# Query-feature pipeline of the linear-attention stage split from two-bank pairs into single-bank units, with its semaphore counts

A Trainium2 kernel in raw Bass, reviewed for correctness before it was run.

## The reference

~~~python
import numpy as np
import jax
import jax.numpy as jnp
def _softmax(x, axis=-1):
    return jax.nn.softmax(x, axis=axis)
def _gelu(x):
    return jax.nn.gelu(x, approximate=True)
def _silu(x):
    return jax.nn.silu(x)
def _sigmoid(x):
    return jax.nn.sigmoid(x)
def _layernorm(x, axis=-1, eps=1e-05):
    m = jnp.mean(x, axis=axis, keepdims=True)
    v = jnp.var(x, axis=axis, keepdims=True)
    return (x - m) / jnp.sqrt(v + eps)
def _scatter_add(tgt, idx, src, axis=0):
    return tgt.at[idx].add(src)
def _segment_sum(src, seg, n):
    return jax.ops.segment_sum(src, seg, n)
kernel_name = 'mk_hybrid_d1_jaxref_r8_bfaee2'
def setup_inputs(seed: int=0):
    np.random.seed(seed)
    _w = jnp.asarray
    def _L0_attn_a_setup():
        import jax, jax.numpy as jnp
        import numpy as np
        B, S, HID, NH = (8, 512, 128, 16)
        D = HID // NH
        LN_EPS = 1e-05
        def _l2norm(a):
            n = jnp.sqrt(jnp.sum(a * a, axis=-1, keepdims=True))
            return a / jnp.maximum(n, 1e-12)
        key = jax.random.key(seed)
        ks = jax.random.split(key, 8)
        s = 0.02
        x = jax.random.normal(ks[0], (B, S, HID), jnp.float32)
        Wq = jax.random.normal(ks[1], (HID, NH * D), jnp.float32) * s
        Wk = jax.random.normal(ks[2], (HID, NH * D), jnp.float32) * s
        Wv = jax.random.normal(ks[3], (HID, NH * D), jnp.float32) * s
        Wbeta = jax.random.normal(ks[4], (HID, NH), jnp.float32) * s
        Wg = jax.random.normal(ks[5], (HID, NH * D), jnp.float32) * s
        Wout = jax.random.normal(ks[6], (NH * D, HID), jnp.float32) * s
        ln_g = jnp.ones((NH * D,), jnp.float32)
        ln_b = jnp.zeros((NH * D,), jnp.float32)
        return {'x': x, 'Wq': Wq, 'Wk': Wk, 'Wv': Wv, 'Wbeta': Wbeta, 'Wg': Wg, 'Wout': Wout, 'ln_g': ln_g, 'ln_b': ln_b}
    _L0_attn_a_in = _L0_attn_a_setup()
    def _L0_attn_b_setup():
        import jax, jax.numpy as jnp
        import numpy as np
        B, N, D = (4, 512, 128)
        H, F = (16, 128)
        HD = D // H
        key = jax.random.key(seed)
        k1, k2, k3, k4, k5 = jax.random.split(key, 5)
        x = jax.random.normal(k1, (B, N, D), dtype=jnp.float32)
        W_qkv = jax.random.normal(k2, (3 * D, D), dtype=jnp.float32) * np.sqrt(2.0 / D)
        proj = jax.random.normal(k3, (H, HD, F), dtype=jnp.float32) / np.sqrt(HD)
        W_out = jax.random.normal(k4, (D, D), dtype=jnp.float32) * np.sqrt(2.0 / D)
        b_out = jnp.zeros((D,), dtype=jnp.float32)
        return {'x': x, 'W_qkv': W_qkv, 'proj': proj, 'W_out': W_out, 'b_out': b_out}
    _L0_attn_b_in = _L0_attn_b_setup()
    def _L0_ffn_setup():
        import jax, jax.numpy as jnp
        import numpy as np
        import math
        N_EXP = 8
        TOP_K = 2
        CAPACITY_FACTOR = 1.25
        def _capacity(num_tokens):
            cap = math.floor(TOP_K * CAPACITY_FACTOR * num_tokens / N_EXP)
            cap += cap % 2
            return int(cap)
        key = jax.random.key(seed)
        k1, k2, k3, k4 = jax.random.split(key, 4)
        B, C, d = (4, 128, 128)
        x = jax.random.normal(k1, (B, C, d), dtype=jnp.float32)
        w_g = jax.random.normal(k2, (d, N_EXP), dtype=jnp.float32) * 0.02
        c_fc = jax.random.normal(k3, (N_EXP, d, 4 * d), dtype=jnp.float32) * 0.02
        c_proj = jax.random.normal(k4, (N_EXP, 4 * d, d), dtype=jnp.float32) * 0.02
        return {'x': x, 'w_g': w_g, 'c_fc': c_fc, 'c_proj': c_proj}
    _L0_ffn_in = _L0_ffn_setup()
    _d = {'L0_attn_a_x': _L0_attn_a_in['x'], 'L0_attn_a_Wq': _L0_attn_a_in['Wq'], 'L0_attn_a_Wk': _L0_attn_a_in['Wk'], 'L0_attn_a_Wv': _L0_attn_a_in['Wv'], 'L0_attn_a_Wbeta': _L0_attn_a_in['Wbeta'], 'L0_attn_a_Wg': _L0_attn_a_in['Wg'], 'L0_attn_a_Wout': _L0_attn_a_in['Wout'], 'L0_attn_a_ln_g': _L0_attn_a_in['ln_g'], 'L0_attn_a_ln_b': _L0_attn_a_in['ln_b'], 'L0_attn_b_W_qkv': _L0_attn_b_in['W_qkv'], 'L0_attn_b_proj': _L0_attn_b_in['proj'], 'L0_attn_b_W_out': _L0_attn_b_in['W_out'], 'L0_attn_b_b_out': _L0_attn_b_in['b_out'], 'L0_ffn_w_g': _L0_ffn_in['w_g'], 'L0_ffn_c_fc': _L0_ffn_in['c_fc'], 'L0_ffn_c_proj': _L0_ffn_in['c_proj']}
    _x0 = _d['L0_attn_a_x']
    _d['L0_attn_a_x'] = jax.random.normal(jax.random.fold_in(jax.random.key(seed), 1), (1, 2048, 128), dtype=_x0.dtype)
    del _x0
    return _d
def reference(L0_attn_a_x, L0_attn_a_Wq, L0_attn_a_Wk, L0_attn_a_Wv, L0_attn_a_Wbeta, L0_attn_a_Wg, L0_attn_a_Wout, L0_attn_a_ln_g, L0_attn_a_ln_b, L0_attn_b_W_qkv, L0_attn_b_proj, L0_attn_b_W_out, L0_attn_b_b_out, L0_ffn_w_g, L0_ffn_c_fc, L0_ffn_c_proj):
    def _L0_attn_a_ref(x, Wq, Wk, Wv, Wbeta, Wg, Wout, ln_g, ln_b):
        import jax, jax.numpy as jnp
        import numpy as np
        B, S, HID, NH = (8, 512, 128, 16)
        D = HID // NH
        LN_EPS = 1e-05
        def _l2norm(a):
            n = jnp.sqrt(jnp.sum(a * a, axis=-1, keepdims=True))
            return a / jnp.maximum(n, 1e-12)
        b, s, _ = x.shape
        nh = Wbeta.shape[1]
        d = Wq.shape[1] // nh
        q = _l2norm((x @ Wq).reshape(b, s, nh, d))
        k = _l2norm((x @ Wk).reshape(b, s, nh, d))
        v = (x @ Wv).reshape(b, s, nh, d)
        beta = jax.nn.sigmoid(x @ Wbeta)
        qT = jnp.moveaxis(q, 1, 0)
        kT = jnp.moveaxis(k, 1, 0)
        vT = jnp.moveaxis(v, 1, 0)
        bT = jnp.moveaxis(beta, 1, 0)
        state0 = jnp.zeros((b, nh, d, d), x.dtype)
        def step(state, inp):
            qt, kt, vt, bt = inp
            kk = kt[..., :, None] * kt[..., None, :]
            bb = bt[..., None, None]
            state = state * (1.0 - bb * kk) + bb * (vt[..., :, None] * kt[..., None, :])
            out_t = jnp.einsum('bhij,bhj->bhi', state, qt)
            return (state, out_t)
        _, outs = jax.lax.scan(step, state0, (qT, kT, vT, bT))
        out = jnp.moveaxis(outs, 0, 1).reshape(b, s, nh * d)
        mu = jnp.mean(out, axis=-1, keepdims=True)
        var = jnp.mean((out - mu) ** 2, axis=-1, keepdims=True)
        out = (out - mu) / jnp.sqrt(var + LN_EPS) * ln_g + ln_b
        out = out * jax.nn.silu(x @ Wg)
        return out @ Wout
    def _L0_attn_b_ref(x, W_qkv, proj, W_out, b_out):
        import jax, jax.numpy as jnp
        import numpy as np
        B, N, D = (4, 512, 128)
        H, F = (16, 128)
        HD = D // H
        b, n, d = x.shape
        qkv = x @ W_qkv.T
        q, k, v = jnp.split(qkv, 3, axis=-1)
        reshp = lambda t: t.reshape(b, n, H, HD).transpose(0, 2, 1, 3)
        q, k, v = (reshp(q), reshp(k), reshp(v))
        q_p = jax.nn.elu(jnp.einsum('bhnd,hdf->bhnf', q, proj)) + 1.0
        k_p = jax.nn.elu(jnp.einsum('bhnd,hdf->bhnf', k, proj)) + 1.0
        kv = jnp.einsum('bhnf,bhnd->bhfd', k_p, v)
        attn = jnp.einsum('bhnf,bhfd->bhnd', q_p, kv)
        k_sum = k_p.sum(axis=2)
        z = 1.0 / (jnp.einsum('bhnf,bhf->bhn', q_p, k_sum) + 1e-08)
        attn = attn * z[..., None]
        attn = attn.transpose(0, 2, 1, 3).reshape(b, n, d)
        return attn @ W_out.T + b_out
    def _L0_ffn_ref(x, w_g, c_fc, c_proj):
        import jax, jax.numpy as jnp
        import numpy as np
        import math
        N_EXP = 8
        TOP_K = 2
        CAPACITY_FACTOR = 1.25
        def _capacity(num_tokens):
            cap = math.floor(TOP_K * CAPACITY_FACTOR * num_tokens / N_EXP)
            cap += cap % 2
            return int(cap)
        B, C, d = x.shape
        T = B * C
        cap = _capacity(T)
        xt = x.reshape(T, d)
        logits = xt @ w_g
        top_v, top_i = jax.lax.top_k(logits, TOP_K)
        full = jnp.full_like(logits, -jnp.inf)
        full = full.at[jnp.arange(T)[:, None], top_i].set(top_v)
        probs = jax.nn.softmax(full, axis=-1)
        exp_mask = jax.nn.one_hot(top_i, N_EXP, dtype=jnp.int32)
        exp_mask = jnp.transpose(exp_mask, (1, 0, 2))
        exp_rank = jnp.cumsum(exp_mask.reshape(TOP_K * T, N_EXP), axis=0) - 1
        exp_rank = exp_rank.reshape(TOP_K, T, N_EXP)
        exp_mask = exp_mask * (exp_rank < cap).astype(jnp.int32)
        exp_rank = jnp.sum(exp_mask * exp_rank, axis=-1)
        exp_weights = exp_mask.astype(x.dtype) * probs[None]
        rank_oh = jax.nn.one_hot(exp_rank, cap, dtype=x.dtype)
        cb_weight = jnp.einsum('kte,ktc->tec', exp_weights, rank_oh)
        sec_mask = (cb_weight != 0).astype(x.dtype)
        exp_batches = jnp.einsum('tec,td->ecd', sec_mask, xt)
        h = jax.nn.gelu(jnp.einsum('ecd,edf->ecf', exp_batches, c_fc), approximate=False)
        exp_out = jnp.einsum('ecf,efd->ecd', h, c_proj)
        out = cb_weight.reshape(T, N_EXP * cap) @ exp_out.reshape(N_EXP * cap, d)
        return out.reshape(B, C, d)
    x = L0_attn_a_x
    x = x + _L0_attn_a_ref(_layernorm(x, axis=-1), L0_attn_a_Wq, L0_attn_a_Wk, L0_attn_a_Wv, L0_attn_a_Wbeta, L0_attn_a_Wg, L0_attn_a_Wout, L0_attn_a_ln_g, L0_attn_a_ln_b)
    x = x + _L0_ffn_ref(_layernorm(x, axis=-1), L0_ffn_w_g, L0_ffn_c_fc, L0_ffn_c_proj)
    x = x + _L0_attn_b_ref(_layernorm(x, axis=-1), L0_attn_b_W_qkv, L0_attn_b_proj, L0_attn_b_W_out, L0_attn_b_b_out)
    x = x + _L0_ffn_ref(_layernorm(x, axis=-1), L0_ffn_w_g, L0_ffn_c_fc, L0_ffn_c_proj)
    return x
_drawn_inputs = setup_inputs
def setup_inputs(seed=0):
    import zlib
    import numpy as np
    out = dict(_drawn_inputs(seed))
    spreads = {'L0_attn_a_ln_g': (1.0, 0.6), 'L0_attn_a_ln_b': (0.0, 2.0), 'L0_attn_b_b_out': (0.0, 0.1)}
    factors = {'L0_attn_a_Wv': 2.799, 'L0_attn_a_Wbeta': 23.841, 'L0_attn_b_proj': 3.14}
    for name, (base, spread) in spreads.items():
        noise = np.random.default_rng([zlib.crc32(name.encode()), seed]).standard_normal(out[name].shape)
        drawn = base * np.exp(spread * noise) if base else spread * noise
        out[name] = jnp.asarray(drawn.astype(out[name].dtype))
    for name, factor in factors.items():
        out[name] = (out[name] * factor).astype(out[name].dtype)
    return out
~~~

## The kernel before

This version passed the check below.

Parts that the change does not touch are left out, as marked.

~~~python
from contextlib import ExitStack
import concourse.bass as bass
from concourse import mybir
F32 = mybir.dt.float32
F32R = mybir.dt.float32r
BF16 = mybir.dt.bfloat16
I32 = mybir.dt.int32
ALU = mybir.AluOpType
ACT = mybir.ActivationFunctionType
AX_X = mybir.AxisListType.X
P = 128
TOK = 2048
D = 128
NT = TOK // P
H = 16
HD = D // H
EPS = 1e-5
BK = 512
NB = TOK // BK
TB = BK // P
QKVB = 3 * D + H
CH = 1024
NCH = TOK // CH
NE = 8
FF = 4 * D
NF = FF // P
CAP = 640
NS = CAP // P
HALF = CAP // 2
KT = 2 * NT
FAR = 65536.0
NG = 4
GH = H // NG
GR = GH * HD
STK = 3 * GR + 1
F = 128
def program(nc, x, Wq, Wk, Wv, Wbeta, Wg, Wout, ln_g, ln_b, W_qkv, proj, W_out, b_out, w_g, c_fc, c_proj, out,
            stages=4):
    ctx = ExitStack()
    def sb(name, shape, dt=F32, stack=None):
        return (stack or ctx).enter_context(nc.sbuf_tensor(name, shape, dt))
    def sem(name):
        return ctx.enter_context(nc.semaphore(name))
    with ctx:
        ps = ctx.enter_context(nc.psum_tensor("ps", [P, 8, BK], F32))
# ... lines 46 to 69 left out
        slots_x = nc.dram_tensor("slots_x", [NE * CAP, D], F32).ap()
        slots_y = nc.dram_tensor("slots_y", [NE * CAP, D], F32).ap()
# ... lines 72 to 191 left out
        kv_copied, kv_turned, kvl_ready = sem("kv_copied"), sem("kv_turned"), sem("kvl_ready")
        qf_mm, qf_exp, qf_ready, at_mm = (sem(n) for n in ("qf_mm", "qf_exp", "qf_ready", "at_mm"))
        at_ready, at_turned, den_ready, rden_ready, att_ready, att_turned, attT_ready, o2_mm, xres_b = (
            sem(n) for n in ("at_ready", "at_turned", "den_ready", "rden_ready", "att_ready", "att_turned",
                             "attT_ready", "o2_mm", "xres_b"))
        stored = sem("stored")
        N_CONST = 5
        block = ctx.enter_context(nc.Block())
        x_t = x.rearrange("a (t p) d -> p (a t) d", p=P)
        out_t = out.rearrange("a (t p) d -> p (a t) d", p=P)
        flat = lambda ap: ap.rearrange("p a b -> p (a b)")
        @block.sync
        def _(sp):
# ... lines 205 to 222 left out
            def experts(k):
# ... lines 224 to 229 left out
                def load(e, b):
                    sp.dma_start(xe[:, b, :, :].rearrange("p s d -> p (s d)"),
                                 slots_x[bass.ds(e * CAP, CAP), :].rearrange("(p s) d -> p (s d)", s=NS)
                                 ).then_inc(xe_in[b], 16)
                def store(e, b, seq):
                    sp.wait_ge(ye_ready, seq + 1)
                    sp.dma_start(slots_y[bass.ds(e * CAP, CAP), :].rearrange("(p s) d -> p (s d)", s=NS),
                                 ye[:, b, :]).then_inc(ye_out[b], 16)
                for b in range(2):
                    load(b, b)
# ... lines 240 to 248 left out
                experts(0)
            if stages >= 3:
                sp.wait_ge(mixed, NT)
                sp.wait_ge(zeroed, 2)
                for r in range(3):
                    for a_ in range(GH):
                        row = GR * r + HD * a_
                        sp.dma_start(projf[row:row + HD, :, a_ * F:(a_ + 1) * F],
                                     proj.rearrange("(g a) d f -> a d g f", a=GH)[a_]).then_inc(proj_in, 16)
                for n, stk in enumerate((kstk, qstk)):
                    sp.wait_ge(part_ready, NB * (n + 1))
                    sp.wait_ge(partlo_ready, NB * (n + 1))
                    for g in range(NG):
                        for r, part in enumerate((part_hi, part_lo, part_hi)):
                            sp.dma_start(stk[GR * r:GR * (r + 1), g, :].bitcast(F32), part[GR * g:GR * (g + 1), :].bitcast(F32)
                                         ).then_inc(stk_in, 16)
            if stages >= 4:
                experts(1)
            last = {1: (xres_a, NB), 2: (mixed, NT), 3: (xres_b, NB + 1), 4: (mixed, 2 * NT)}[stages]
            sp.wait_ge(*last)
            sp.dma_start(out_t, xres[:]).then_inc(stored, 16)
            sp.wait_ge(stored, 16)
        @block.gpsimd
        def _(pool):
            pool.memset(zero_rows[:], 0.0).then_inc(zeroed, 1)
            for ring, free in ((scan_done, 2), (read_ready, HD), (out_ready, 2), (oT_ready, 2), (krep_used, 1),
                               (update_ready, 1), (h_mm, 2 * NF), (ye_mm, 2), (h_ready, 2), (xeT_ready, 1),
                               (ye_ready, 1), (ye_out[0], 16), (ye_out[1], 16), (qf_ready, 2), (at_mm, 2),
                               (at_ready, 1), (xres_b, 1)):
                pool.sem_inc(ring, free)
            pool.memset(ident[:], 0.0)
            pool.memset(before_bf[:], -1.0)
            pool.memset(sel_f[:], 0.0)
            pool.memset(headsum[:], 1.0)
            pool.memset(ones_bf[:], 1.0)
            pool.memset(ones_row[:], 1.0)
            pool.memset(eps_col[:], EPS)
            pool.memset(first_tile[:], 1.0)
            for e in range(NE):
                pool.memset(expert_base[:, e, :], float(CAP * e))
                pool.memset(low_first[:, :, e], float(NE - e))
            pool.memset(minus_one[:], -1.0).then_inc(const_made, 1)
            pool.wait_ge(const_made, 1)
            pool.affine_select(out=ident[:], in_=ident[:], compare_op=ALU.not_equal, fill=1.0, base=0,
                               pattern=[[-1, P]], channel_multiplier=1).then_inc(const_made, 1)
            pool.affine_select(out=before_bf[:], in_=before_bf[:], compare_op=ALU.is_ge, fill=0.0, base=0,
                               pattern=[[-1, P]], channel_multiplier=1).then_inc(const_made, 1)
            pool.affine_select(out=sel_f[:].rearrange("p i (h j) -> p i h j", j=HD),
                               in_=sel_f[:].rearrange("p i (h j) -> p i h j", j=HD),
                               compare_op=ALU.not_equal, fill=1.0, base=0,
                               pattern=[[-1, HD], [-HD, H], [0, HD]], channel_multiplier=1).then_inc(sel_made, 1)
            pool.affine_select(out=headsum[:], in_=headsum[:], compare_op=ALU.is_ge, fill=0.0, base=0,
                               pattern=[[-HD, 32]], channel_multiplier=1).then_inc(const_made, 1)
            pool.wait_ge(const_made, 4)
            pool.affine_select(out=headsum[:], in_=headsum[:], compare_op=ALU.is_ge, fill=0.0, base=HD - 1,
# ... lines 304 to 311 left out
            def experts(k):
                pool.wait_ge(index_ready, 2 * k + 1)
                pool.wait_ge(slots_clear, 16 * NE)
                for j in range(KT):
                    pool.indirect_dma_start(
                        out=slots_x, out_offset=bass.IndirectOffsetOnAxis(ap=put_at[:, j:j + 1], axis=0),
                        in_=xn[:, j % NT, :], in_offset=None, bounds_check=NE * CAP - 1, oob_is_err=False,
                    ).then_inc(scattered, 16)
                pool.wait_ge(index_ready, 2 * k + 2)
                for b in range(2):
                    pool.wait_ge(ye_out[b], 16 * (NE // 2) * (k + 1) + 16)
                for t in range(NT):
                    for kk in range(2):
                        j = kk * NT + t
                        pool.indirect_dma_start(
                            out=got[:, j, :], out_offset=None, in_=slots_y,
                            in_offset=bass.IndirectOffsetOnAxis(ap=get_at[:, j:j + 1], axis=0),
                        ).then_inc(gathered[t], 16)
            if stages >= 2:
                experts(0)
            if stages >= 3:
# ... lines 333 to 335 left out
                pool.memset(kvl[:], 0.0).then_inc(ones_made, 1)
                for n, stk in enumerate((pstk, kstk, qstk)):
                    pool.wait_ge(ones_made, n + 1)
                    pool.memset(stk[3 * GR:STK, :, :].bitcast(F32), 1.0).then_inc(ones_made, 1)
# ... lines 340 to 342 left out
        def _(act):
            copy = lambda o, i: act.activation(o, i, ACT.Copy)
            def layer_norm(n):
                act.wait_ge(ln_mv, NT * (n + 1))
                act.activation(std[:], mv[:, :, 1], ACT.Sqrt, bias=eps_col[:]).then_inc(ln_std, 1)
            def turned(n):
                for c in range(NB):
                    act.wait_ge(xn_turned, NB * n + c + 1)
                    copy(xnT[:, c * BK:(c + 1) * BK], ps[:, c, :]).then_inc(xnT_ready, 1)
            act.wait_ge(const_made, N_CONST)
            layer_norm(0)
# ... lines 354 to 369 left out
            for c in range(NB):
                for n, dst in enumerate((khi, vhi, qT, bkT)):
                    act.wait_ge(qkv_turned, 4 * c + n + 1)
                    copy(dst[:, c * BK:(c + 1) * BK], ps[:, 4 * (c % 2) + n, :]).then_inc(hi_ready, 1)
            with act.Fori(0, NCH) as c:
                for i in range(HD):
                    act.wait_ge(krep_used, c * HD + i + 2)
                    act.activation(decay[:, i % 2, :], decay[:, i % 2, :], ACT.Identity, scale=-1.0,
                                   bias=1.0).then_inc(decay_ready, 1)
                for ib in range(2):
                    act.wait_ge(out_ready, c * 2 + ib + 3)
                    copy(oT[:, ib, bass.ds(c * CH, CH)],
                         flat(ps[:, 4 + 2 * ib:6 + 2 * ib, :])).then_inc(oT_ready, 1)
            act.wait_ge(read_ready, HD + HD * NCH)
            for c in range(NB):
                act.wait_ge(gate_mm, c + 1)
                act.activation(qT[:, c * BK:(c + 1) * BK], ps[:, 4 + c, :], ACT.Silu).then_inc(gate_ready, 1)
            for c in range(2 * NB):
                act.wait_ge(o_turned, c + 1)
# ... lines 389 to 392 left out
            for c in range(NB):
                act.wait_ge(xn_turned, NB + c + 1)
                act.activation(bkT[:, c * BK:(c + 1) * BK], ps[:, c, :], ACT.Identity, scale=lng[:],
                               bias=lnb[:]).then_inc(nT_ready, 1)
            def experts(k, n):
                layer_norm(n)
# ... lines 399 to 403 left out
                with act.Fori(0, NE // 2) as pair:
                    for b in range(2):
                        e = pair * 2
                        s = k * NE + e + b
                        act.wait_ge(h_mm, s * NF + NF)
                        copy(wfc[:, b, :], flat(cfc_sb[:, bass.ds(e + b, 1), :])).then_inc(wfc_ready, 1)
                        act.wait_ge(xe_turned, s + 1)
                        copy(xeT[:, b, :], flat(ps[:, 0:2, :])[:, 0:CAP]).then_inc(xeT_ready, 1)
                        for f in range(NF):
                            act.wait_ge(h_mm, s * NF + f + 1 + 2 * NF)
# ... lines 414 to 420 left out
            if stages >= 3:
                layer_norm(3)
                turned(3)
                for c in range(NB):
                    act.wait_ge(qkv2_mm, c + 1)
                    if c == 0:
                        act.wait_ge(ones_made, 1)
                    copy(vaug[:, TB * c:TB * c + TB, :, 0:GR],
                         ps[:, 4 + c, :].rearrange("p (t g r) -> p t g r", t=TB, g=NG)).then_inc(v2_ready, 1)
                act.wait_ge(proj_in, 16 * 3 * GH)
                copy(flat(pstk[0:3 * GR, :, :]), flat(projf[:])).then_inc(pstk_ready, 1)
                for n in range(2):
                    if n:
                        act.wait_ge(stk_in, 16 * 3 * NG)
                    for c in range(NB):
                        act.wait_ge(qkv2_mm, NB * (n + 1) + c + 1)
                        copy(part_hi[:, c * BK:(c + 1) * BK], ps[:, 4 * n + c, :]).then_inc(part_ready, 1)
                for s in range(2 * NT):
                    act.wait_ge(kf_mm, s + 1)
                    if s >= 3:
                        act.wait_ge(kf_ready, s - 2)
                    act.activation(expo[:, s % 3, :], flat(ps[:, 2 * (s % 3):2 * (s % 3) + 2, :]), ACT.Exp,
                                   bias=minus_one[:]).then_inc(kf_exp, 1)
                act.wait_ge(kv_mm, 2 * NT)
                for gm in range(2):
                    rows = slice(64 * gm, 64 * gm + GR + 1)
                    copy(kv_sb[rows, :, :], ps[rows, 6:8, :]).then_inc(kv_copied, 1)
                act.wait_ge(kf_ready, 2 * NT)
                def query_exp(c, j):
                    act.wait_ge(qf_mm, c * 8 + j + 1)
                    act.wait_ge(qf_ready, c * 8 + j + 1)
                    act.activation(expo[:, j % 2, :], flat(ps[:, 2 * (j % 2):2 * (j % 2) + 2, :]), ACT.Exp,
                                   bias=minus_one[:]).then_inc(qf_exp, 1)
                def copy_at(c):
                    act.wait_ge(at_mm, c * 8 + 10)
                    copy(flat(at_sb[:]), flat(ps[:, 4:6, :])).then_inc(at_ready, 1)
                def copy_attT(c):
                    act.wait_ge(att_turned, c + 1)
                    copy(attT[:], ps[:, 6, :]).then_inc(attT_ready, 1)
                for j in range(8):
                    query_exp(0, j)
                with act.Fori(1, NB) as c:
                    for j in range(8):
                        query_exp(c, j)
                        if j == 0:
                            copy_at(c - 1)
                        if j == 5:
                            copy_attT(c - 1)
                copy_at(NB - 1)
                copy_attT(NB - 1)
            if stages >= 4:
                experts(1, 4)
        @block.vector
        def _(dve):
            def layer_norm(n, src, dst):
                for t in range(NT):
                    if n == 0 and t % TB == 0:
                        dve.wait_ge(x_in[t // TB], 16)
                    if n == 1 and t % 2 == 0:
                        dve.wait_ge(otok_ready, t // 2 + 1)
# ... lines 481 to 498 left out
            for c in range(NB):
                tt = slice(TB * c, TB * c + TB)
                dve.wait_ge(norm_ready, c + 1)
                dve.tensor_scalar(rnorm[:, tt, :], rnorm[:, tt, :], 1e-12, None, ALU.max).then_inc(rn_clamped, 1)
                dve.wait_ge(rn_clamped, c + 1)
                dve.reciprocal(rnorm[:, tt, :], rnorm[:, tt, :]).then_inc(rn_ready, 1)
# ... lines 505 to 509 left out
            for c in range(NB):
                tt = slice(TB * c, TB * c + TB)
                dve.wait_ge(unit_ready, c + 1)
                dve.tensor_tensor(bk[:, tt, :].rearrange("p t (h d) -> p t h d", d=HD),
# ... lines 514 to 516 left out
            for c in range(NB):
                cc = slice(c * BK, (c + 1) * BK)
                for n, (hi, lo) in enumerate(((khi, klo), (vhi, vlo))):
                    dve.wait_ge(hi_ready, 4 * c + n + 1)
                    dve.tensor_tensor(lo[:, cc], ps[:, 4 * (c % 2) + n, :], hi[:, cc].bitcast(F32),
                                      ALU.subtract).then_inc(lo_ready, 1)
            dve.wait_ge(qkv_turned, 4 * NB)
# ... lines 524 to 545 left out
            for c in range(NB):
                cc = slice(c * BK, (c + 1) * BK)
                dve.wait_ge(nT_ready, c + 1)
                dve.wait_ge(gate_ready, c + 1)
                dve.tensor_tensor(gated[:, cc], bkT[:, cc], qT[:, cc], ALU.mult).then_inc(gated_ready, 1)
            for c in range(NB):
                dve.wait_ge(y_mm, c + 1)
                rows = flat(xres[:, TB * c:TB * c + TB, :])
                dve.tensor_tensor(rows, ps[:, 4 + c, :], rows, ALU.add).then_inc(xres_a, 1)
            def experts(k, n):
# ... lines 556 to 565 left out
                dve.wait_ge(logit_mm, k + 1)
                dve.tensor_copy(flat(lg[:]), ps[:, 4, 0:NT * NE]).then_inc(logit_ready, 1)
                dve.wait_ge(logit_ready, k + 1)
                by_choice = lambda c: chosen[:, :, c * NT:(c + 1) * NT].rearrange("p e t -> p t e")
                wide = lambda ap: ap.unsqueeze(2).broadcast_to((P, NT, NE))
                over_e = lambda t: t[:].rearrange("p e t -> p t e")
                for c, src in enumerate((lg, lg2)):
                    link(dve.tensor_reduce(top[:, c, :], src[:], AX_X, ALU.max))
                    link(dve.tensor_tensor(ranked[:], src[:], wide(top[:, c, :]), ALU.is_equal))
                    link(dve.tensor_tensor(ranked[:], ranked[:], low_first[:], ALU.mult))
                    link(dve.tensor_reduce(best[:, c, :], ranked[:], AX_X, ALU.max))
                    link(dve.tensor_tensor(by_choice(c), ranked[:], wide(best[:, c, :]), ALU.is_equal))
                    if c == 0:
                        link(dve.scalar_tensor_tensor(out=lg2[:], in0=by_choice(0), scalar=-1e30, in1=lg[:],
                                                      op0=ALU.mult, op1=ALU.add))
                dve.tensor_copy(chosen_bf[:], flat(chosen[:])).then_inc(chosen_ready, 1)
                dve.tensor_tensor(gap[:], top[:, 0, :], top[:, 1, :], ALU.subtract).then_inc(gap_ready, 1)
                link(dve.tensor_tensor(table2[:], chosen[:], expert_base[:], ALU.mult))
                link(dve.tensor_reduce(base[:], over_e(table2), AX_X, ALU.add))
                dve.wait_ge(count_mm, k + 1)
                link(dve.tensor_tensor_scan(out=upto[:], data0=flat(first_tile[:]), data1=ps[:, 5, 0:NE * KT],
                                            initial=0.0, op0=ALU.mult, op1=ALU.add))
                link(dve.tensor_tensor(flat(table[:]), ps[:, 5, NE * KT:2 * NE * KT], upto[:], ALU.add))
                link(dve.tensor_tensor(table[:], table[:], chosen[:], ALU.mult))
                link(dve.tensor_reduce(rank[:], over_e(table), AX_X, ALU.add))
# ... lines 591 to 595 left out
                dve.tensor_scalar(get_at[:], slot2[:], FAR, float(NE * CAP - 1), ALU.add,
                                  ALU.min).then_inc(index_ready, 1)
                dve.wait_ge(prob_ready, 2 * k + 2)
                dve.tensor_tensor(weight[:], prob[:], kept[:], ALU.mult).then_inc(weight_ready, 1)
                with dve.Fori(0, NE // 2) as pair:
                    for b in range(2):
                        e = pair * 2
                        s = k * NE + e + b
                        dve.wait_ge(ye_mm, s + 3)
                        dve.wait_ge(ye_out[b], 16 * (NE // 2) * k + e * 8 + 16)
                        dve.tensor_copy(ye[:, b, :], flat(ps[:, 6:8, :])[:, 0:NS * D]).then_inc(ye_ready, 1)
                dve.wait_ge(weight_ready, k + 1)
                def second(t):
# ... lines 609 to 622 left out
            if stages >= 3:
# ... lines 624 to 626 left out
                dve.wait_ge(pstk_ready, 1)
                lo = slice(2 * GR, 3 * GR)
                dve.tensor_tensor(flat(pstk[lo, :, :]), flat(projf[lo, :, :]), flat(pstk[lo, :, :]).bitcast(F32),
                                  ALU.subtract).then_inc(pstklo_ready, 1)
                for n in range(2):
                    if n:
                        dve.wait_ge(stk_in, 16 * 3 * NG)
                    for c in range(NB):
                        cc = slice(c * BK, (c + 1) * BK)
                        dve.wait_ge(part_ready, NB * n + c + 1)
                        dve.tensor_tensor(part_lo[:, cc], ps[:, 4 * n + c, :], part_hi[:, cc].bitcast(F32),
                                          ALU.subtract).then_inc(partlo_ready, 1)
                for s in range(2 * NT):
                    dve.wait_ge(kf_exp, s + 1)
                    if s >= 3:
                        dve.wait_ge(kv_mm, s - 2)
                    dve.scalar_tensor_tensor(out=feat[:, s % 3, :], in0=expo[:, s % 3, :], scalar=1.0,
                                             in1=flat(ps[:, 2 * (s % 3):2 * (s % 3) + 2, :]), op0=ALU.min,
                                             op1=ALU.max).then_inc(kf_ready, 1)
                dve.wait_ge(kv_turned, 1)
                dve.wait_ge(ones_made, 1)
                heads = ps[:, 4:6, :].rearrange("p m (q a c) -> p q m a c", q=2, a=GH)
                kvl_v = kvl[:].rearrange("p (q m a) c -> p q m a c", q=2, m=2)
                for a_ in range(GH):
                    cols = slice(HD * a_, HD * (a_ + 1))
                    dve.tensor_copy(kvl_v[:, :, :, a_, cols], heads[:, :, :, a_, cols]).then_inc(kvl_ready, 1)
                    dve.tensor_copy(kvl_v[:, :, :, a_, GR + a_:GR + a_ + 1],
                                    heads[:, :, :, a_, GR:GR + 1]).then_inc(kvl_ready, 1)
                dve.wait_ge(kv_mm, 2 * NT)
                def query_feat(c, j):
                    dve.wait_ge(qf_exp, c * 8 + j + 1)
                    dve.wait_ge(at_mm, c * 8 + j + 1)
                    dve.scalar_tensor_tensor(out=feat[:, j % 2, :], in0=expo[:, j % 2, :], scalar=1.0,
                                             in1=flat(ps[:, 2 * (j % 2):2 * (j % 2) + 2, :]), op0=ALU.min,
                                             op1=ALU.max).then_inc(qf_ready, 1)
                def divide(c):
                    dve.wait_ge(at_turned, c + 1)
                    by_tok = flat(ps[:, 6:8, :]).rearrange("p (t g r) -> p t g r", t=TB, g=NG)
                    dve.tensor_scalar(den[:].rearrange("p t (g a) -> p t g a", g=NG),
                                      by_tok[:, :, :, GR:GR + GH], 1e-8, None, ALU.add).then_inc(den_ready, 1)
                    dve.wait_ge(den_ready, c + 1)
                    dve.reciprocal(rden[:], den[:]).then_inc(rden_ready, 1)
                    dve.wait_ge(rden_ready, c + 1)
                    for t in range(TB):
                        dve.tensor_tensor(
                            att[:, t, :].rearrange("p (g a d) -> p g a d", g=NG, a=GH),
                            by_tok[:, t, :, 0:GR].rearrange("p g (a d) -> p g a d", a=GH),
                            rden[:, t, :].rearrange("p (g a) -> p g a", g=NG).unsqueeze(3).broadcast_to(
                                (P, NG, GH, HD)), ALU.mult).then_inc(att_ready, 1)
                def add_b(c):
                    dve.wait_ge(o2_mm, c + 1)
                    rows = flat(xres[:, bass.ds(c * TB, TB), :])
                    dve.tensor_tensor(rows, ps[:, 7, :], rows, ALU.add).then_inc(xres_b, 1)
                for j in range(8):
                    query_feat(0, j)
                with dve.Fori(1, NB) as c:
                    for j in range(8):
                        query_feat(c, j)
                        if j == 2:
                            divide(c - 1)
                        if j == 7:
                            add_b(c - 1)
# ... lines 689 to 693 left out
        def _(pe):
            def mm(o, lhsT, rhs, start=True, stop=True, **kw):
                return pe.matmul(o, lhsT, rhs, start=start, stop=stop, **kw)
            def turn(n, base):
# ... lines 698 to 711 left out
            for t in range(NT):
                pe.wait_ge(xnT_ready, t // TB + 1)
                if t >= 4:
                    pe.wait_ge(raw_ready, t - 3)
                mm(ps[:, 4 + t % 4, 0:QKVB], xnT[:, t * P:(t + 1) * P], wall[:]).then_inc(qkv_mm, 1)
            pe.wait_ge(raw_ready, NT)
            for c in range(NB):
# ... lines 719 to 731 left out
            def repeat(c, i, bank, hi, lo, done):
                for h in range(2):
                    cols = bass.ds(c * CH + h * BK, BK)
                    mm(ps[:, bank + h, :], sel[:, i, :], hi[:, cols], stop=False)
                    ins = mm(ps[:, bank + h, :], sel[:, i, :], lo[:, cols], start=False)
                ins.then_inc(done, 1)
            def sum_rows(c, ib):
                pe.wait_ge(read_ready, c * HD + HD + 4 * ib + 4)
                pe.wait_ge(oT_ready, c * 2 + ib + 1)
                for h in range(2):
                    for im in range(4):
                        ins = mm(ps[32 * im:32 * im + 32, 4 + 2 * ib + h, :], headsum[:],
                                 read[:, 4 * ib + im, h * BK:(h + 1) * BK], tile_position=(0, 32 * im))
                ins.then_inc(out_ready, 1)
# ... lines 746 to 755 left out
            for c in range(NB):
                mm(ps[:, 4 + c, :], wgate[:], xnT[:, c * BK:(c + 1) * BK]).then_inc(gate_mm, 1)
            pe.wait_ge(krep_used, HD * NCH + 1)
            pe.wait_ge(update_ready, HD * NCH + 1)
# ... lines 760 to 776 left out
            def experts(k, n):
                turn(n, n)
                pe.wait_ge(ye_ready, k * NE + 1)
                for t in range(NT):
                    pe.wait_ge(xnT_ready, (n - 1 if n < 2 else n - 1) * NB + t // TB + 1)
                    ins = mm(ps[:, 4, t * NE:(t + 1) * NE], xnT[:, t * P:(t + 1) * P], wg_sb[:])
                ins.then_inc(logit_mm, 1)
                pe.wait_ge(chosen_ready, k + 1)
                mm(ps[:, 5, 0:NE * KT], ones_bf[:], chosen_bf[:])
                mm(ps[:, 5, NE * KT:2 * NE * KT], before_bf[:], chosen_bf[:]).then_inc(count_mm, 1)
                pe.wait_ge(cproj_in, 16)
                with pe.Fori(0, NE // 2) as pair:
                    for b in range(2):
# ... lines 790 to 798 left out
                        for f in range(NF):
                            pe.wait_ge(h_ready, s * NF + f + 1)
                            for a_ in range(2):
                                ins = mm(ps[:, 2 + 2 * (f % 2) + a_, 0:HALF], wfc[:, b, f * P:(f + 1) * P],
                                         xeT[:, b, a_ * HALF:(a_ + 1) * HALF])
                            ins.then_inc(h_mm, 1)
                        pe.wait_ge(h_ready, s * NF + NF + 2)
                        pe.wait_ge(ye_ready, s + 1)
                        for i in range(NS):
                            for f in range(NF):
                                ins = mm(ps[:, 6 + i // TB, (i % TB) * P:(i % TB + 1) * P],
                                         hT[:, b, f, i * P:(i + 1) * P], cproj_sb[:, bass.ds(e + b, 1), f, :],
                                         start=f == 0, stop=f == NF - 1)
                        ins.then_inc(ye_mm, 1)
            if stages >= 2:
                experts(0, 2)
            if stages >= 3:
                turn(3, 3)
                for t in range(NT):
                    pe.wait_ge(xnT_ready, 2 * NB + t // TB + 1)
                    ins = mm(ps[:, 4 + t // TB, (t % TB) * P:(t % TB + 1) * P], xnT[:, t * P:(t + 1) * P], wvT[:])
                    if t % TB == TB - 1:
                        ins.then_inc(qkv2_mm, 1)
                for c in range(NB):
                    mm(ps[:, c, :], wkT[:], xnT[:, c * BK:(c + 1) * BK]).then_inc(qkv2_mm, 1)
                for c in range(NB):
                    pe.wait_ge(v2_ready, c + 1)
                    mm(ps[:, 4 + c, :], wqT[:], xnT[:, c * BK:(c + 1) * BK]).then_inc(qkv2_mm, 1)
                def key_features(s):
                    t, gp = divmod(s, 2)
                    if s >= 3:
                        pe.wait_ge(kf_ready, s - 2)
                    for gm in range(2):
                        g = 2 * gp + gm
                        ins = mm(ps[:, 2 * (s % 3) + gm, :], kstk[:, g, t * P:(t + 1) * P], pstk[:, g, :])
                    ins.then_inc(kf_mm, 1)
                pe.wait_ge(stk_in, 16 * 3 * NG)
                pe.wait_ge(ones_made, 4)
                pe.wait_ge(pstklo_ready, 1)
                pe.wait_ge(partlo_ready, 2 * NB)
                for s in range(3):
                    key_features(s)
                for s in range(2 * NT):
                    t, gp = divmod(s, 2)
                    pe.wait_ge(kf_ready, s + 1)
                    for gm in range(2):
                        ins = mm(ps[64 * gm:64 * gm + GR + 1, 6 + gp, :], vaug[:, t, 2 * gp + gm, :],
                                 feat[:, s % 3, gm * BK:(gm + 1) * BK], start=t == 0, stop=t == NT - 1,
                                 tile_position=(0, 64 * gm))
                    ins.then_inc(kv_mm, 1)
                    if s + 3 < 2 * NT:
                        key_features(s + 3)
                for gm in range(2):
                    rows = slice(64 * gm, 64 * gm + GR + 1)
                    pe.wait_ge(kv_copied, gm + 1)
                    for n in range(2 * GH):
                        gp, a_ = divmod(n, GH)
                        ins = pe.transpose(ps[:, 4 + gm, n * 64:n * 64 + GR + 1],
                                           kv_sb[rows, gp, a_ * F:(a_ + 1) * F], ident[rows, rows])
                ins.then_inc(kv_turned, 1)
                def query_features(c, j):
                    gp, a_ = divmod(j, GH)
                    pe.wait_ge(qf_ready, c * 8 + j + 1)
                    for gm in range(2):
                        g = 2 * gp + gm
                        ins = mm(ps[:, 2 * (j % 2) + gm, :], pstk[:, g, a_ * F:(a_ + 1) * F],
                                 qstk[:, g, bass.ds(c * BK, BK)])
                    ins.then_inc(qf_mm, 1)
                pe.wait_ge(stk_in, 2 * 16 * 3 * NG)
                pe.wait_ge(kvl_ready, 2 * GH)
                def attend(c, j):
                    gp, a_ = divmod(j, GH)
                    for gm in range(2):
                        h = (2 * gp + gm) * GH + a_
                        ins = mm(ps[64 * gm:64 * gm + 64, 4 + gp, :], kvl[:, h, :],
                                 feat[:, j % 2, gm * BK:(gm + 1) * BK], start=a_ == 0, stop=a_ == GH - 1,
                                 tile_position=(0, 64 * gm))
                    ins.then_inc(at_mm, 1)
                def turn_at(c):
                    pe.wait_ge(at_ready, c + 2)
                    pe.wait_ge(xres_b, c + 1)
                    for t in range(TB):
                        for gp in range(2):
                            col = (2 * (t % 2) + gp) * P
                            ins = pe.transpose(ps[:, 6 + t // 2, col:col + P], at_sb[:, gp, t * P:(t + 1) * P],
                                               ident[:])
                    ins.then_inc(at_turned, 1)
                def turn_att(c):
                    pe.wait_ge(att_ready, c * TB + TB)
                    for t in range(TB):
                        ins = pe.transpose(ps[:, 6, t * P:(t + 1) * P], att[:, t, :], ident[:])
                    ins.then_inc(att_turned, 1)
                def out_b(c):
                    pe.wait_ge(attT_ready, c + 1)
                    for t in range(TB):
                        mm(ps[:, 7, t * P:(t + 1) * P], attT[:, t * P:(t + 1) * P], woT[:], stop=False)
                        ins = mm(ps[:, 7, t * P:(t + 1) * P], ones_row[:], bout_row[:], start=False)
                    ins.then_inc(o2_mm, 1)
                def chunk(c, first=False, final=False):
                    for j in range(8):
                        pe.wait_ge(qf_ready, c * 8 + j + 3)
                        if j < 6:
                            query_features(c, j + 2)
                        elif not final:
                            query_features(c + 1, j - 6)
                        if j == 0:
                            pe.wait_ge(at_ready, c + 1)
                        attend(c, j)
                        if not first:
                            if j == 0:
                                turn_at(c - 1)
                            if j == 4:
                                turn_att(c - 1)
                            if j == 6:
                                out_b(c - 1)
                query_features(0, 0)
                query_features(0, 1)
                chunk(0, first=True)
                with pe.Fori(1, NB - 1) as c:
                    chunk(c)
                chunk(NB - 1, final=True)
                turn_at(NB - 1)
                turn_att(NB - 1)
                out_b(NB - 1)
            if stages >= 4:
                experts(1, 4)
_INS = ["L0_attn_a_x", "L0_attn_a_Wq", "L0_attn_a_Wk", "L0_attn_a_Wv", "L0_attn_a_Wbeta", "L0_attn_a_Wg",
        "L0_attn_a_Wout", "L0_attn_a_ln_g", "L0_attn_a_ln_b", "L0_attn_b_W_qkv", "L0_attn_b_proj",
        "L0_attn_b_W_out", "L0_attn_b_b_out", "L0_ffn_w_g", "L0_ffn_c_fc", "L0_ffn_c_proj"]
def kernel(**inputs):
    import numpy as np
    import concourse.bacc as bacc
    from concourse.bass_utils import run_bass_kernel_spmd
    nc = bacc.Bacc("TRN2", target_bir_lowering=False, num_devices=1)
    arrays, args = {}, []
    for name in _INS:
        a = np.ascontiguousarray(inputs[name])
        arrays["in_" + name] = a
        args.append(nc.dram_tensor("in_" + name, a.shape, mybir.dt.from_np(a.dtype), kind="ExternalInput").ap())
    out = nc.dram_tensor("out_0", (1, TOK, D), F32, kind="ExternalOutput").ap()
# ... lines 939 to 942 left out
~~~

## The change

The query-side loop of the second attention layer moves data from TensorE to ScalarE `Exp` to the VectorE min/max combine, one pair of PSUM banks per step. The change makes one bank the unit of hand-over, so `qf_mm`, `qf_exp` and `qf_ready` each advance twice per step. ScalarE can then start on the first half while TensorE fills the second, and TensorE can refill a bank as soon as VectorE has finished that half. The initial credit of `qf_ready` rises from 2 to 4, and `attend` waits for both halves of its step.

~~~diff
--- before.py
+++ after.py
@@ -272,9 +272,9 @@
         def _(pool):
             pool.memset(zero_rows[:], 0.0).then_inc(zeroed, 1)
             for ring, free in ((scan_done, 2), (read_ready, HD), (out_ready, 2), (oT_ready, 2), (krep_used, 1),
                                (update_ready, 1), (h_mm, 2 * NF), (ye_mm, 2), (h_ready, 2), (xeT_ready, 1),
-                               (ye_ready, 1), (ye_out[0], 16), (ye_out[1], 16), (qf_ready, 2), (at_mm, 2),
+                               (ye_ready, 1), (ye_out[0], 16), (ye_out[1], 16), (qf_ready, 4), (at_mm, 2),
                                (at_ready, 1), (xres_b, 1)):
                 pool.sem_inc(ring, free)
             pool.memset(ident[:], 0.0)
             pool.memset(before_bf[:], -1.0)
@@ -446,12 +446,14 @@
                     rows = slice(64 * gm, 64 * gm + GR + 1)
                     copy(kv_sb[rows, :, :], ps[rows, 6:8, :]).then_inc(kv_copied, 1)
                 act.wait_ge(kf_ready, 2 * NT)
                 def query_exp(c, j):
-                    act.wait_ge(qf_mm, c * 8 + j + 1)
-                    act.wait_ge(qf_ready, c * 8 + j + 1)
-                    act.activation(expo[:, j % 2, :], flat(ps[:, 2 * (j % 2):2 * (j % 2) + 2, :]), ACT.Exp,
-                                   bias=minus_one[:]).then_inc(qf_exp, 1)
+                    for gm in range(2):
+                        u = c * 16 + 2 * j + gm
+                        act.wait_ge(qf_mm, u + 1)
+                        act.wait_ge(qf_ready, u + 1)
+                        act.activation(expo[:, j % 2, gm * BK:(gm + 1) * BK], ps[:, 2 * (j % 2) + gm, :], ACT.Exp,
+                                       bias=minus_one[:]).then_inc(qf_exp, 1)
                 def copy_at(c):
                     act.wait_ge(at_mm, c * 8 + 10)
                     copy(flat(at_sb[:]), flat(ps[:, 4:6, :])).then_inc(at_ready, 1)
                 def copy_attT(c):
@@ -653,13 +655,15 @@
                     dve.tensor_copy(kvl_v[:, :, :, a_, GR + a_:GR + a_ + 1],
                                     heads[:, :, :, a_, GR:GR + 1]).then_inc(kvl_ready, 1)
                 dve.wait_ge(kv_mm, 2 * NT)
                 def query_feat(c, j):
-                    dve.wait_ge(qf_exp, c * 8 + j + 1)
                     dve.wait_ge(at_mm, c * 8 + j + 1)
-                    dve.scalar_tensor_tensor(out=feat[:, j % 2, :], in0=expo[:, j % 2, :], scalar=1.0,
-                                             in1=flat(ps[:, 2 * (j % 2):2 * (j % 2) + 2, :]), op0=ALU.min,
-                                             op1=ALU.max).then_inc(qf_ready, 1)
+                    for gm in range(2):
+                        cc = slice(gm * BK, (gm + 1) * BK)
+                        dve.wait_ge(qf_exp, c * 16 + 2 * j + gm + 1)
+                        dve.scalar_tensor_tensor(out=feat[:, j % 2, cc], in0=expo[:, j % 2, cc], scalar=1.0,
+                                                 in1=ps[:, 2 * (j % 2) + gm, :], op0=ALU.min,
+                                                 op1=ALU.max).then_inc(qf_ready, 1)
                 def divide(c):
                     dve.wait_ge(at_turned, c + 1)
                     by_tok = flat(ps[:, 6:8, :]).rearrange("p (t g r) -> p t g r", t=TB, g=NG)
                     dve.tensor_scalar(den[:].rearrange("p t (g a) -> p t g a", g=NG),
@@ -857,14 +861,13 @@
                                            kv_sb[rows, gp, a_ * F:(a_ + 1) * F], ident[rows, rows])
                 ins.then_inc(kv_turned, 1)
                 def query_features(c, j):
                     gp, a_ = divmod(j, GH)
-                    pe.wait_ge(qf_ready, c * 8 + j + 1)
                     for gm in range(2):
                         g = 2 * gp + gm
-                        ins = mm(ps[:, 2 * (j % 2) + gm, :], pstk[:, g, a_ * F:(a_ + 1) * F],
-                                 qstk[:, g, bass.ds(c * BK, BK)])
-                    ins.then_inc(qf_mm, 1)
+                        pe.wait_ge(qf_ready, c * 16 + 2 * j + gm + 1)
+                        mm(ps[:, 2 * (j % 2) + gm, :], pstk[:, g, a_ * F:(a_ + 1) * F],
+                           qstk[:, g, bass.ds(c * BK, BK)]).then_inc(qf_mm, 1)
                 pe.wait_ge(stk_in, 2 * 16 * 3 * NG)
                 pe.wait_ge(kvl_ready, 2 * GH)
                 def attend(c, j):
                     gp, a_ = divmod(j, GH)
@@ -895,15 +898,15 @@
                         ins = mm(ps[:, 7, t * P:(t + 1) * P], ones_row[:], bout_row[:], start=False)
                     ins.then_inc(o2_mm, 1)
                 def chunk(c, first=False, final=False):
                     for j in range(8):
-                        pe.wait_ge(qf_ready, c * 8 + j + 3)
                         if j < 6:
                             query_features(c, j + 2)
                         elif not final:
                             query_features(c + 1, j - 6)
                         if j == 0:
                             pe.wait_ge(at_ready, c + 1)
+                        pe.wait_ge(qf_ready, c * 16 + 2 * j + 6)
                         attend(c, j)
                         if not first:
                             if j == 0:
                                 turn_at(c - 1)
~~~

## The check

The check is the build for the chip, then a run in the instruction-level simulator with its race detector on. The run must end, and the outputs must be finite and agree with the reference within bounds. The ways it can end:

A. it passes
B. a data race: two accesses to the same memory (SBUF, PSUM or DRAM) that nothing orders, a PSUM bank conflict among them
C. a semaphore race: a wait that different increments can meet, or an increment or clear that is not ordered with a wait and can change what the wait sees
D. deadlock or hang: instructions wait on each other for ever, whether the build finds the cycle, the simulator stops, or the run times out
E. NaN or inf turns up in an output or on the way
F. wrong values: finite, but they differ from the reference by more than the check allows
G. a read of memory that was never written or still holds another tile's data, or an access out of bounds
H. the build refuses the kernel: no space, an operand or instruction that the hardware rules do not allow, or a check of the builder such as low-precision accumulation
I. the chip stops the program with an error

## The review, before the run

Notation: step s = 8c + j, unit u = 2s + gm. Unit u owns PSUM bank `2 * (j % 2) + gm` and one half of `expo[:, j % 2]` and `feat[:, j % 2]`. Units u and u-4 share all three.

**PSUM banks 0-3.**
- PE writes after `pe.wait_ge(qf_ready, c * 16 + 2 * j + gm + 1)`. With 4 credits this means u-3 VectorE completions, so units 0..u-4 are done.
- VectorE finishes u-4 only after `dve.wait_ge(qf_exp, ...+ gm + 1)`, so ScalarE's read of that bank is finished too.
- ScalarE reads after `qf_mm >= u + 1`, now incremented by each matmul. VectorE reads after `qf_exp >= u + 1`.
- The chain per bank is therefore PE, ACT, DVE, PE.
- The new overlap is PE on one bank of a pair while DVE or ACT uses the other, or ACT on one while DVE uses the other. `ps` is `[P, 8, BK]` F32 and 512 fp32 fill one 2 KiB bank, so these are distinct banks. The Trainium skill's PSUM page allows concurrent access by different engines to different banks.

**`expo`.** ScalarE overwrites unit u's half after `act.wait_ge(qf_ready, u + 1)`, which means VectorE has finished reading unit u-4. VectorE reads after the matching `qf_exp`. Safe.

**`feat`.**
- `attend(c, j)` reads both halves and waits for `c * 16 + 2 * j + 6`. Less 4 credits, that is 2s+2 completions, units 0..2s+1: exactly both halves.
- VectorE rewrites after `at_mm >= 8c + j + 1`. With 2 credits, attends 0..s-2 are done. `at_mm` still advances once per step, after the gm = 1 matmul, so one wait before the inner loop covers both halves.

**Totals.** `qf_ready` ends at 4 + 64 = 68. The last wait, with c = 3 and j = 7, is 48 + 14 + 6 = 68. `qf_mm` and `qf_exp` each reach 64, and their last waits are 64. No visible wait still uses the old counts.

**Start.** Units 0-3 need counts 1-4, met by the credit alone. Earlier users of banks 0-3 are closed because PE waited for every `kf_ready`. `expo` is closed by `act.wait_ge(kf_ready, 2 * NT)` and `feat` by `dve.wait_ge(kv_mm, 2 * NT)`.

**Two incrementers of `qf_ready`.** Pool adds 4 at the start. VectorE's first increment follows PE's first `qf_ready` wait through `qf_mm` and `qf_exp`, so it comes after the credit. Later increments come from VectorE in program order.

**Deadlock.**
- At step s, PE issues units of s+2, which need feats of s. Those need exps of s, and their matmuls were issued two steps before.
- Feat s needs attend s-2, already issued.
- The moved wait in `chunk` is already met after `query_features` for non-final steps. In the final chunk at j = 6 and 7 it is the only guard, and it stands before `attend`.
- At j = 0, `at_ready >= c + 1` needs `copy_at(c - 1)`. That follows `query_exp(c, 0)`, whose matmuls came at j = 6 of the previous chunk.
- `divide`, `add_b`, `turn_at`, `turn_att` and `out_b` keep their places and counts.

**Loops.** `query_features(c + 1, j - 6)` gives 16(c+1) + 2(j-6) + gm + 1, the right unit across the chunk edge. The register expressions have the same form as those already used in `Fori`.

**Shapes and numerics.** Exp output and input are both `[P, BK]`. The VectorE operands are `[P, BK]` slices of the same tensors. The arithmetic per element is unchanged, and every half is written before it is read.

**After the loop.** Stage 4 reuses banks 0-3 on PE after the 68 wait, so all readers are finished.

The place that deserves the least trust is the `attend` wait with its constant 6, together with the credit of 4. An unseen wait on `qf_ready` in the omitted lines would also matter, though none is needed there.

Chances: A 93%, B 2%, C 1%, D 2%, E 0.3%, F 0.7%, G 0.3%, H 0.5%, I 0.2%.

Forecast: A

## The result

The version passed the check.

## Which parts matter

Each of these was run through the same check:

- the change without its part at lines 450 to 453 (from `act.wait_ge(qf_mm, c * 8 + j + 1)`) of the kernel before: failed with a data race ("PsumBankConflict: PSUM bank conflict (core 0): Activation READ(ps) and the earlier PE WRITE(ps) both use PSUM bank 1, partitions 0-31, and nothing orders them: the earlier instruction is PE instruction #812 and engine Activation is only synchronized with PE instructions through #811. Two engines may not access one 2048-byte PSUM bank within the same 32-partition quadrant at the same time, reads included and whether or not their bytes overlap (here partitions 0-127 on PE and 0-127 on Activation): the bank is one single-ported RAM per partition and the har")
- the change without its part at lines 657 to 661 (from `dve.wait_ge(qf_exp, c * 8 + j + 1)`) of the kernel before: failed with a data race ("RaceCondition: Single-core race (core 0) / READ(expo) without proper synchronization with prior op WRITE(expo) which is Activation instruction #196, but this READ is only synchronized with Activation instructions through #195. / Prior Instruction I-1176 : ACT Activation wait:S[qf_ready]>=2 out=[dt.float32@expo_set+512:[[3072, 128], [1, 512]]] in=[dt.float32@ps_set+512:[[4096, 128], [1, 512]], dt.float32@minus_one_set:[[1, 128], [1, 1]], 1, 0] func=ActivationFunctionType.Exp  update:S[qf_exp]++1")
- the change without its part at lines 861 to 866 (from `pe.wait_ge(qf_ready, c * 8 + j + 1)`) of the kernel before: failed with a data race ("PsumBankConflict: PSUM bank conflict (core 0): Activation READ(ps) and the earlier PE WRITE(ps) both use PSUM bank 0, partitions 0-31, and nothing orders them: the earlier instruction is PE instruction #815 and engine Activation is only synchronized with PE instructions through #812. Two engines may not access one 2048-byte PSUM bank within the same 32-partition quadrant at the same time, reads included and whether or not their bytes overlap (here partitions 0-127 on PE and 0-127 on Activation): the bank is one single-ported RAM per partition and the har")

## Why

Throughout, step s = 8c + j, unit u = 2s + gm, and `qf_ready` starts with a credit of 4.

**ScalarE's read of a PSUM bank.** The new `query_exp` waits for `qf_mm` at u + 1, and each matmul now carries its own `.then_inc(qf_mm, 1)`. The run with the old `query_exp` shows why both must move together. Its first wait was `c * 8 + j + 1` = 1 for c = 0, j = 0, which the new TensorE code meets after the matmul into bank 0 alone. The old `activation` then read both banks, and the tool reported a PSUM bank conflict on bank 1.

**VectorE's read of `expo`.** The new wait `c * 16 + 2 * j + gm + 1` names the half about to be read. With the old wait the first value is again 1, met by unit 0's `Exp`. The tool named the unordered write: `expo_set+512`, with `wait:S[qf_ready]>=2`. Since ScalarE waits for u + 1, that is unit 1, the second half of step 0.

**TensorE's refill of a bank.** Unit u waits for `c * 16 + 2 * j + gm + 1` = u + 1. Less the credit, that is u − 3 VectorE completions, units 0 to u − 4, and u − 4 is the previous user of the same bank. VectorE's completion of u − 4 follows ScalarE's read of it through `qf_exp`, so one wait covers both readers.

The run with the old `query_features` broke this. Its wait for step 2 was 3, which the credit of 4 meets before any bank has been read. TensorE could then write bank 0 again, while ScalarE's unit 0 was ordered only after step 0's matmuls. The tool reported a conflict on bank 0. TensorE could not be past step 2, because the next wait in `chunk` asks for 6, that is two real completions. The run changed the wait and the `qf_mm` increments together, so it does not separate the two.

**`attend` reading `feat`.** It waits for `c * 16 + 2 * j + 6`. Less 4, that is 2s + 2 completions, exactly both halves of step s. For steps that first call `query_features` for s + 2, that call's gm = 1 wait is also 2s + 6, so the line adds nothing there. It matters at j = 6 and 7 of the final chunk, where no `query_features` is called.

With the old line instead, the wait at c = 3, j = 6 would be 33. The last `query_features` (step 31) had asked for 64, that is units 0 to 59, so units 60 and 61 would have nothing ordering them before `attend`. Not run.

**The credit.** The last wait is 48 + 14 + 6 = 68, and 4 + 64 increments reach it exactly. With a credit of 2 the total would be 66: step 30's wait of 66 would be met, and the last `attend` would wait for 68 for ever. Not run.

**`feat` being rewritten.** The wait `at_mm >= c * 8 + j + 1`, with its credit of 2, means attends 0 to s − 2 are done. It stands once, before the two halves, and `at_mm` still counts steps. The passing run agrees; no run changed it.

The evidence shows that the ScalarE, VectorE and TensorE parts are each needed beside the others. The credit and the `attend` wait were never removed alone, so their roles rest on counting. Nothing shows whether the finer hand-over is faster.

## On a chip

No chip run is shown, so whether the split saves time and how the chip's `Exp` compares with the reference both stay open. TensorE can now work in one bank of a pair while ScalarE or VectorE uses the other; the Trainium skill's PSUM page reports that two engines on different banks ran clean on trn2, which supports this pattern but is no run of this kernel.

## The review in hindsight

The forecast was right. The deciding step was turning each threshold into units: "With 4 credits this means u-3 VectorE completions, so units 0..u-4 are done", joined to the remark that units u and u-4 share bank, `expo` half and `feat` half. The run with the old TensorE part failed where that relation breaks: a wait of 3 under a credit of 4.

The check of the totals, 68 against 68, and the remark that the moved wait is "the only guard" at j = 6 and 7 of the final chunk also hold when counted again. The `attend` wait and the credit, named as deserving the least trust, were not among the parts left out in the runs, so nothing shown tests that ranking. No real flaw appears.

## What to carry to other kernels

When a hand-over is split into smaller units, recount every producer, consumer and credit in the new unit. In the runs above, leaving any one of the three engines on the old count gave a data race. For each wait, subtract the credit and name the last unit it proves finished. Before a refill, check that this reaches the previous user of the same bank or half buffer and that every other reader of it is ordered before that completion; before a read, check that it reaches the unit about to be read. An old threshold under a raised credit may be met before any work is done, and an old threshold on a counter that now moves twice per step can be met at the first step when half the data is there, and at later steps before any of that step's data is.
